# Phase 1 (first layernorm, QKV and linear attention) software pipeline deepened from three stages to four

A Trainium2 kernel in raw Bass, reviewed for correctness before it was run.

## The reference

~~~python
import numpy as np
import jax
import jax.numpy as jnp
def _softmax(x, axis=-1):
    return jax.nn.softmax(x, axis=axis)
def _gelu(x):
    return jax.nn.gelu(x, approximate=True)
def _silu(x):
    return jax.nn.silu(x)
def _sigmoid(x):
    return jax.nn.sigmoid(x)
def _layernorm(x, axis=-1, eps=1e-05):
    m = jnp.mean(x, axis=axis, keepdims=True)
    v = jnp.var(x, axis=axis, keepdims=True)
    return (x - m) / jnp.sqrt(v + eps)
def _scatter_add(tgt, idx, src, axis=0):
    return tgt.at[idx].add(src)
def _segment_sum(src, seg, n):
    return jax.ops.segment_sum(src, seg, n)
kernel_name = 'mk_decoder_preln_d1_seqx_r8_fc4bb7'
def setup_inputs(seed: int=0):
    np.random.seed(seed)
    _w = jnp.asarray
    def _rec_inputs():
        import jax
        import jax.numpy as jnp
        _rk = jax.random.key(seed)
        x = 0.0002417 + 0.9998 * jax.random.normal(jax.random.fold_in(_rk, 1), (32, 128, 128), jnp.float32)
        _lenS = 128 - jax.random.randint(jax.random.fold_in(_rk, 7), (32,), 0, max(1, 128 // 4) + 1, jnp.int32)
        _lenS2 = 77 - jax.random.randint(jax.random.fold_in(_rk, 8), (32,), 0, max(1, 77 // 4) + 1, jnp.int32)
        _ctx_1024P = jax.random.normal(jax.random.fold_in(_rk, 11), (32, 16, 128), jnp.float32)
        _ctx_1024c = jax.random.dirichlet(jax.random.fold_in(_rk, 511), 0.3 * jnp.ones((16,), jnp.float32), (32, 77))
        _ctx_1024t = jnp.einsum('bsk,bkd->bsd', _ctx_1024c, _ctx_1024P)
        _ctx_1024t = _ctx_1024t * jax.lax.rsqrt(jnp.mean(jnp.square(_ctx_1024t)) + 1e-12) * 0.953939
        ctx_1024 = 7.22013e-05 + 1.00017 * (_ctx_1024t + 0.3 * jax.random.normal(jax.random.fold_in(_rk, 611), (32, 77, 128), jnp.float32))
        return (x, ctx_1024)
    x, ctx_1024 = _rec_inputs()
    def _L0_attn_setup():
        import jax, jax.numpy as jnp
        import numpy as np
        FEATS = 128
        HEAD = 16
        HEAD_DIM = FEATS // HEAD
        EPS = 1e-12
        def _l2norm(t):
            n = jnp.sqrt(jnp.sum(t * t, axis=-1, keepdims=True))
            return t / jnp.maximum(n, EPS)
        key = jax.random.key(seed)
        ks = jax.random.split(key, 10)
        s = 0.02
        inp = {'x': jax.random.normal(ks[0], (4, 256, FEATS), dtype=jnp.float32), 'Wq': jax.random.normal(ks[1], (FEATS, FEATS), dtype=jnp.float32) * s, 'bq': jnp.zeros((FEATS,), dtype=jnp.float32), 'Wk': jax.random.normal(ks[2], (FEATS, FEATS), dtype=jnp.float32) * s, 'bk': jnp.zeros((FEATS,), dtype=jnp.float32), 'Wv': jax.random.normal(ks[3], (FEATS, FEATS), dtype=jnp.float32) * s, 'bv': jnp.zeros((FEATS,), dtype=jnp.float32), 'Wo': jax.random.normal(ks[4], (FEATS, FEATS), dtype=jnp.float32) * s, 'bo': jnp.zeros((FEATS,), dtype=jnp.float32), 'm': jnp.full((HEAD,), 0.5, dtype=jnp.float32)}
        return inp
    _L0_attn_all = _L0_attn_setup()
    _L0_attn_in = {k: v for k, v in _L0_attn_all.items() if k in ('Wq', 'bq', 'Wk', 'bk', 'Wv', 'bv', 'Wo', 'bo', 'm')}
    del _L0_attn_all
    def _L0_xattn_setup():
        import jax, jax.numpy as jnp
        import numpy as np
        EMBED = 128
        HEADS = 16
        HEAD_DIM = EMBED // HEADS
        EXP_DIM = 2 * HEAD_DIM
        def _feature_map(x, fm_w, fm_b):
            z = jnp.einsum('nshd,ed->nshe', x, fm_w) + fm_b
            return jnp.concatenate([jnp.exp(z), jnp.exp(-z)], axis=-1)
        key = jax.random.key(seed)
        ks = jax.random.split(key, 7)
        N, S = (4, 256)
        values = jax.random.normal(ks[0], (N, S, EMBED), dtype=jnp.float32)
        keys_ = jax.random.normal(ks[1], (N, S, EMBED), dtype=jnp.float32)
        query = jax.random.normal(ks[2], (N, S, EMBED), dtype=jnp.float32)
        fm_w = jnp.eye(HEAD_DIM, dtype=jnp.float32) + 0.02 * jax.random.normal(ks[3], (HEAD_DIM, HEAD_DIM), dtype=jnp.float32)
        fm_b = 0.02 * jax.random.normal(ks[4], (HEAD_DIM,), dtype=jnp.float32)
        fc_w = jax.random.normal(ks[5], (EMBED, HEADS * EXP_DIM), dtype=jnp.float32) * (1.0 / np.sqrt(HEADS * EXP_DIM))
        fc_b = jnp.zeros((EMBED,), dtype=jnp.float32)
        return {'values': values, 'keys': keys_, 'query': query, 'fm_w': fm_w, 'fm_b': fm_b, 'fc_w': fc_w, 'fc_b': fc_b}
    _L0_xattn_all = _L0_xattn_setup()
    _L0_xattn_in = {k: v for k, v in _L0_xattn_all.items() if k in ('fm_w', 'fm_b', 'fc_w', 'fc_b')}
    del _L0_xattn_all
    def _L0_ffn_setup():
        import jax, jax.numpy as jnp
        import numpy as np
        B, S, H = (2, 256, 128)
        N, F, SF, K = (16, 128, 512, 1)
        key = jax.random.key(seed)
        ks = jax.random.split(key, 7)
        std = 0.02
        return {'hidden_states': jax.random.normal(ks[0], (B, S, H), dtype=jnp.float32), 'router_w': jax.random.normal(ks[1], (N, H), dtype=jnp.float32) * std, 'gate_up_proj': jax.random.normal(ks[2], (N, H, 2 * F), dtype=jnp.float32) * std, 'down_proj': jax.random.normal(ks[3], (N, F, H), dtype=jnp.float32) * std, 'shared_gate_w': jax.random.normal(ks[4], (SF, H), dtype=jnp.float32) * std, 'shared_up_w': jax.random.normal(ks[5], (SF, H), dtype=jnp.float32) * std, 'shared_down_w': jax.random.normal(ks[6], (H, SF), dtype=jnp.float32) * std}
    _L0_ffn_all = _L0_ffn_setup()
    _L0_ffn_in = {k: v for k, v in _L0_ffn_all.items() if k in ('router_w', 'gate_up_proj', 'down_proj', 'shared_gate_w', 'shared_up_w', 'shared_down_w')}
    del _L0_ffn_all
    return {'x': x, 'ctx_1024': ctx_1024, 'L0_attn_Wq': _L0_attn_in['Wq'], 'L0_attn_bq': _L0_attn_in['bq'], 'L0_attn_Wk': _L0_attn_in['Wk'], 'L0_attn_bk': _L0_attn_in['bk'], 'L0_attn_Wv': _L0_attn_in['Wv'], 'L0_attn_bv': _L0_attn_in['bv'], 'L0_attn_Wo': _L0_attn_in['Wo'], 'L0_attn_bo': _L0_attn_in['bo'], 'L0_attn_m': _L0_attn_in['m'], 'L0_xattn_fm_w': _L0_xattn_in['fm_w'], 'L0_xattn_fm_b': _L0_xattn_in['fm_b'], 'L0_xattn_fc_w': _L0_xattn_in['fc_w'], 'L0_xattn_fc_b': _L0_xattn_in['fc_b'], 'L0_ffn_router_w': _L0_ffn_in['router_w'], 'L0_ffn_gate_up_proj': _L0_ffn_in['gate_up_proj'], 'L0_ffn_down_proj': _L0_ffn_in['down_proj'], 'L0_ffn_shared_gate_w': _L0_ffn_in['shared_gate_w'], 'L0_ffn_shared_up_w': _L0_ffn_in['shared_up_w'], 'L0_ffn_shared_down_w': _L0_ffn_in['shared_down_w']}
def reference(x, ctx_1024, L0_attn_Wq, L0_attn_bq, L0_attn_Wk, L0_attn_bk, L0_attn_Wv, L0_attn_bv, L0_attn_Wo, L0_attn_bo, L0_attn_m, L0_xattn_fm_w, L0_xattn_fm_b, L0_xattn_fc_w, L0_xattn_fc_b, L0_ffn_router_w, L0_ffn_gate_up_proj, L0_ffn_down_proj, L0_ffn_shared_gate_w, L0_ffn_shared_up_w, L0_ffn_shared_down_w):
    import jax
    import jax.numpy as jnp
    def _L0_attn_ref(x, Wq, bq, Wk, bk, Wv, bv, Wo, bo, m):
        import jax, jax.numpy as jnp
        import numpy as np
        FEATS = 128
        HEAD = 16
        HEAD_DIM = FEATS // HEAD
        EPS = 1e-12
        def _l2norm(t):
            n = jnp.sqrt(jnp.sum(t * t, axis=-1, keepdims=True))
            return t / jnp.maximum(n, EPS)
        b, n, f = x.shape
        def proj(W, bias):
            y = x @ W + bias
            return y.reshape(b, n, HEAD, HEAD_DIM).transpose(0, 2, 1, 3)
        q = _l2norm(proj(Wq, bq))
        k = _l2norm(proj(Wk, bk))
        v = proj(Wv, bv)
        sim = jnp.einsum('bhid,bhjd->bhij', q, k)
        sigma_m = jax.nn.sigmoid(m).reshape(1, HEAD, 1, 1)
        scaling = jnp.asarray(n, dtype=x.dtype) ** sigma_m
        attn = sim / scaling
        out = jnp.einsum('bhij,bhjd->bhid', attn, v)
        out = out.transpose(0, 2, 1, 3).reshape(b, n, f)
        return out @ Wo + bo
    def _L0_xattn_ref(values, keys, query, fm_w, fm_b, fc_w, fc_b):
        import jax, jax.numpy as jnp
        import numpy as np
        EMBED = 128
        HEADS = 16
        HEAD_DIM = EMBED // HEADS
        EXP_DIM = 2 * HEAD_DIM
        def _feature_map(x, fm_w, fm_b):
            z = jnp.einsum('nshd,ed->nshe', x, fm_w) + fm_b
            return jnp.concatenate([jnp.exp(z), jnp.exp(-z)], axis=-1)
        N, S, _ = query.shape
        v = values.reshape(N, -1, HEADS, HEAD_DIM)
        k = keys.reshape(N, -1, HEADS, HEAD_DIM)
        q = query.reshape(N, -1, HEADS, HEAD_DIM)
        v, k, q = (_feature_map(x, fm_w, fm_b) for x in (v, k, q))
        scores = jnp.einsum('nqhd,nkhd->nhqk', q, k) / jnp.sqrt(jnp.float32(EMBED))
        attn = jax.nn.softmax(scores, axis=-1)
        out = jnp.einsum('nhql,nlhd->nqhd', attn, v)
        out = out.reshape(N, S, HEADS * EXP_DIM)
        return out @ fc_w.T + fc_b
    def _L0_ffn_ref(hidden_states, router_w, gate_up_proj, down_proj, shared_gate_w, shared_up_w, shared_down_w):
        import jax, jax.numpy as jnp
        import numpy as np
        B, S, H = (2, 256, 128)
        N, F, SF, K = (16, 128, 512, 1)
        b, s, h = hidden_states.shape
        hidden = hidden_states.reshape(-1, h)
        t = hidden.shape[0]
        logits = hidden @ router_w.T
        top_vals, top_idx = jax.lax.top_k(logits, K)
        scores = jnp.full_like(logits, -jnp.inf)
        scores = scores.at[jnp.arange(t)[:, None], top_idx].set(top_vals)
        scores = jax.nn.sigmoid(scores.astype(jnp.float32)).astype(hidden.dtype)
        routed_in = hidden[None, :, :] * scores.T[:, :, None]
        gate_up = jnp.einsum('nth,nhf->ntf', routed_in, gate_up_proj)
        gate, up = jnp.split(gate_up, 2, axis=-1)
        routed_out = jnp.einsum('ntf,nfh->nth', up * jax.nn.silu(gate), down_proj)
        expert_sum = routed_out.sum(axis=0)
        shared = jax.nn.silu(hidden @ shared_gate_w.T) * (hidden @ shared_up_w.T) @ shared_down_w.T
        return (shared + expert_sum).reshape(b, s, h)
    x = x + _L0_attn_ref(_layernorm(x, axis=-1), L0_attn_Wq, L0_attn_bq, L0_attn_Wk, L0_attn_bk, L0_attn_Wv, L0_attn_bv, L0_attn_Wo, L0_attn_bo, L0_attn_m)
    x = x + _L0_xattn_ref(ctx_1024, ctx_1024, _layernorm(x, axis=-1), L0_xattn_fm_w, L0_xattn_fm_b, L0_xattn_fc_w, L0_xattn_fc_b)
    x = x + _L0_ffn_ref(_layernorm(x, axis=-1), L0_ffn_router_w, L0_ffn_gate_up_proj, L0_ffn_down_proj, L0_ffn_shared_gate_w, L0_ffn_shared_up_w, L0_ffn_shared_down_w)
    return x
_drawn_inputs = setup_inputs
def setup_inputs(seed=0):
    import zlib
    import numpy as np
    out = dict(_drawn_inputs(seed))
    spreads = {'L0_attn_bq': (0.0, 0.742),
     'L0_attn_bk': (0.0, 0.4),
     'L0_attn_bv': (0.0, 0.411),
     'L0_attn_bo': (0.0, 0.1),
     'L0_attn_m': (0.5, 0.6),
     'L0_xattn_fc_b': (0.0, 0.8)}
    factors = {'L0_attn_Wk': 3.65,
     'L0_attn_Wv': 4.106,
     'L0_ffn_router_w': 8.0,
     'L0_ffn_gate_up_proj': 8.0,
     'L0_ffn_down_proj': 8.0,
     'L0_ffn_shared_gate_w': 8.0,
     'L0_ffn_shared_up_w': 8.0,
     'L0_ffn_shared_down_w': 8.0}
    for name, (base, spread) in spreads.items():
        noise = np.random.default_rng([zlib.crc32(name.encode()), seed]).standard_normal(out[name].shape)
        drawn = base * np.exp(spread * noise) if base else spread * noise
        out[name] = jnp.asarray(drawn.astype(out[name].dtype))
    for name, factor in factors.items():
        out[name] = (out[name] * factor).astype(out[name].dtype)
    return out
~~~

## The kernel before

This version passed the check below.

Parts that the change does not touch are left out, as marked.

~~~python
import math
from contextlib import ExitStack
import concourse.bass as bass
from concourse import mybir
ALU = mybir.AluOpType
ACT = mybir.ActivationFunctionType
AX = mybir.AxisListType
F32 = mybir.dt.float32
BF16 = mybir.dt.bfloat16
I32 = mybir.dt.int32
U32 = mybir.dt.uint32
P = 128
HEADS, HD = 16, 8
EX = 2 * HD
HALF = HEADS // 2
LN_EPS, L2_EPS = 1e-5, 1e-12
PARTS = 3
Q_PART = (0, 0, 0, 1, 1, 2)
K_PART = (0, 1, 2, 0, 1, 0)
Q_RUNS = ((0, 0, 3), (3, 1, 2), (5, 2, 1))
K_RUNS = ((0, 0, 3), (3, 0, 2), (5, 0, 1))
ROWS = len(Q_PART) * EX
SHIFT_ROWS = ROWS + PARTS
def decoder_layer(nc, t, out):
    B, S, D = t["x"].shape
    KEYS = t["ctx_1024"].shape[1]
    EXPERTS, _, FF3 = t["expert_w"].shape
    FF = FF3 // 3
    SF = t["shared_gateT"].shape[1]
    CH = SF // P
    TOK = B * S
    JP = 4
    NG = B // JP
    GT = JP * S
    JK = JP * KEYS
    JA = 2
    NA = B // JA
    NBUF = 4
    RING = 8
    TILES = TOK // P + EXPERTS
    SLOTS = TILES * P
    ROW = D + 4
    assert S == D == P and FF == P and HEADS * HD == D and GT == 512
    SCORE_SCALE = float(D) ** -0.5
    UNITS = ((0, 6), (6, 11), (11, 16))
    with ExitStack() as ctx:
        def sb(name, shape, dt=F32):
            return ctx.enter_context(nc.sbuf_tensor(name, shape, dt))
        def arena(name, size):
            start = nc.sbuf_base
            ctx.enter_context(nc.sbuf_tensor(name, [P, size // 4], F32))
            def phase():
                at = [start]
                def place(n, shape, dt=F32):
                    tile = nc.alloc_sbuf_tensor_at(n, shape, dt, offset=at[0])
                    words = 1
                    for d in shape[1:]:
                        words *= d
                    at[0] += -(-words * mybir.dt.size(dt) // 32) * 32
                    assert at[0] <= start + size, (n, at[0] - start)
                    return tile
                return place
            return phase
        def sem(name):
            return ctx.enter_context(nc.semaphore(name))
        bank = [ctx.enter_context(nc.psum_tensor(f"bank{i}", [P, 512], F32)) for i in range(8)]
        qparts = nc.dram_tensor("qparts", (HEADS, EX, PARTS, TOK), BF16).ap()
        kparts = nc.dram_tensor("kparts", (PARTS, EX, HEADS, B * KEYS), BF16).ap()
        sorted_in = nc.dram_tensor("sorted_in", (SLOTS, ROW), F32).ap()
        routed = nc.dram_tensor("routed", (TOK + SLOTS, D), F32).ap()
# ... lines 71 to 109 left out
        for n in ("const_in", "weights_in", "fill_set", "carried", "filled", "cast", "map_ready", "esc", "esc_dve",
                  "inv_ready", "stat1", "mean1", "std1", "rstd1", "bias1", "xn1", "xT1p", "xT1", "qkvp", "qkv1",
                  "sq1", "ss1", "nrm1", "nmax1", "rn1", "qkn1", "qTp", "qT1", "kvp", "mt1", "mwp", "mw1", "yp",
                  "xb1", "x1", "stat2", "mean2", "std2", "rstd2", "bias2", "xn2", "xT2p", "xT2", "zqp", "qf", "qhi",
# ... lines 114 to 129 left out
        def seqs(tile, g, n=JP):
            return tile[:, bass.ds(g * n, n)]
        def is_first(g):
            return isinstance(g, int) and g == 0
        def wait_on_copy(v, semaphore, value):
            v.wait_ge(semaphore, value)
            v.tensor_copy(carrier[:], eps[:])
        CONSTS = [(ident, "ident"), (headmask, "headmask"), (signs, "signs"), (signcol, "signcol"),
# ... lines 138 to 141 left out
        ROWS_BCAST = [(bqkv[:, 0:D], "L0_attn_bq"), (bqkv[:, D:2 * D], "L0_attn_bk"),
                      (bqkv[:, 2 * D:3 * D], "L0_attn_bv"), (bo[:], "L0_attn_bo"), (fcb[:], "L0_xattn_fc_b")]
        LATE = [(fcw, "fc_wT"), (rw, "router_wT"), (sg, "shared_gateT"), (su, "shared_upT"), (sd, "shared_downT")]
        def ap_of(a):
            return a if isinstance(a, bass.AP) else a[:]
        def sp_phase0(sp):
            sp.dma_start(xs[:, 0:JP], x_seq(0)).then_inc(x_in[0], 16)
# ... lines 149 to 152 left out
        N_CONST = 16 * (len(CONSTS) + len(ROWS_BCAST))
        def dve_phase0(v):
            v.memset(eps[:], LN_EPS)
            v.memset(ones_b[:], 1.0)
            v.memset(vals[:], 1.0).then_inc(s["set"], 1)
            v.wait_ge(s["const_in"], N_CONST)
            v.tensor_copy(ident_b[:], ident[:]).then_inc(s["cast"], 1)
            v.tensor_copy(before[:], before_f[:]).then_inc(s["cast"], 1)
            v.tensor_tensor(map_w[:], map_w[:], signs[:], ALU.mult).then_inc(s["map_ready"], 1)
            v.tensor_tensor(map_b[:, 1:2], map_b[:, 0:1], signcol[:], ALU.mult).then_inc(s["map_ready"], 1)
            v.wait_ge(s["esc"], 1)
            v.tensor_scalar(inv_scale[:, 1:2], inv_scale[:, 0:1], 1.0, None, ALU.add).then_inc(s["esc_dve"], 1)
            v.wait_ge(s["esc_dve"], 1)
            v.reciprocal(inv_scale[:, 2:3], inv_scale[:, 1:2]).then_inc(s["esc_dve"], 1)
        def act_phase0(a):
            a.wait_ge(s["const_in"], N_CONST)
            a.activation(inv_scale[:, 0:1], m_col[:], ACT.Exp, scale=-1.0).then_inc(s["esc"], 1)
            a.wait_ge(s["esc_dve"], 2)
            a.activation(inv_scale[:, 3:4], inv_scale[:, 2:3], ACT.Exp, scale=-math.log(float(S))).then_inc(s["inv_ready"], 1)
        def x_seq(g):
            return t["x"][bass.ds(g * JP, JP)].rearrange("b p f -> p b f")
        qkv = [sb(f"qkv{i}", [P, JP, 3 * D]) for i in range(2)]
        ctx_s = [sb(f"ctx{i}", [KEYS, JP, D]) for i in range(2)]
        early = arena("early", 32768)
        sb1 = early()
        ln_stats = [sb1(f"ln_stats{k}", [P, JP, 6]) for k in range(2)]
        ln_mv = [sb1(f"ln_mv{k}", [P, JP, 2]) for k in range(2)]
        ln_std = [sb1(f"ln_std{k}", [P, JP]) for k in range(2)]
        ln_rstd = [sb1(f"ln_rstd{k}", [P, JP]) for k in range(2)]
        ln_bias = [sb1(f"ln_bias{k}", [P, JP]) for k in range(2)]
        xnT = [sb1(f"xnT{i}", [P, GT]) for i in range(2)]
        sq = sb1("sq", [P, JP, 2 * D])
        ss = sb1("ss", [P, JP * 2 * HEADS])
        nrm = sb1("nrm", [P, JP * 2 * HEADS])
        rn = sb1("rn", [P, JP * 2 * HEADS])
        qT = sb1("qT", [P, GT])
        mt = sb1("mt", [P, GT])
        mw = sb1("mw", [P, GT])
        xn2 = [sb1(f"xn2_{i}", [P, JP, D]) for i in range(2)]
        def sp_phase1(sp):
            sp.dma_start(seqs(xs, 1), x_seq(1)).then_inc(x_in[1], 16)
            with sp.Fori(1, NG // 2) as g2:
                for par in range(2):
                    sp.wait_ge(x_in[par], g2 * 16)
                    sp.dma_start(seqs(xs, g2 * 2 + par), x_seq(g2 * 2 + par)).then_inc(x_in[par], 16)
        def loop1(eng, step):
            step((0, 0, 0), None, None)
            step((1, 1, 0), (0, 0, 0), None)
            with eng.Fori(0, NG // 2 - 1) as g2:
                step((g2 * 2 + 2, 0, g2 + 1), (g2 * 2 + 1, 1, g2), (g2 * 2, 0, g2))
                step((g2 * 2 + 3, 1, g2 + 1), (g2 * 2 + 2, 0, g2 + 1), (g2 * 2 + 1, 1, g2))
            step(None, (NG - 1, 1, NG // 2 - 1), (NG - 2, 0, NG // 2 - 1))
            step(None, None, (NG - 1, 1, NG // 2 - 1))
        def x_of(g, j):
            return xs[:, bass.ds(g * JP + j, 1)].rearrange("p o f -> p (o f)")
        def dve_phase1(v):
            def statistics(g, k, stat, mean):
                for j in range(JP):
                    i = v.bn_stats(ln_stats[k][:, j], x_of(g, j))
                i.then_inc(s[stat], 1)
                wait_on_copy(v, s[stat], g + 1)
                for j in range(JP):
                    i = v.bn_aggr(ln_mv[k][:, j], ln_stats[k][:, j])
                i.then_inc(s[mean], 1)
            def scale_and_bias(g, k, std_s, rstd_s, bias_s):
                v.wait_ge(s[std_s], g + 1)
                v.reciprocal(ln_rstd[k][:], ln_std[k][:]).then_inc(s[rstd_s], 1)
                v.wait_ge(s[rstd_s], g + 1)
                v.scalar_tensor_tensor(out=ln_bias[k][:], in0=ln_mv[k][:, :, 0], scalar=-1.0, in1=ln_rstd[k][:],
                                       op0=ALU.mult, op1=ALU.mult).then_inc(s[bias_s], 1)
            def step(front, middle, back):
                if front:
                    g, par, g2 = front
                    v.wait_ge(x_in[par], g2 * 16 + 16)
                    statistics(g, 0, "stat1", "mean1")
                if middle:
                    g, par, _ = middle
                    v.wait_ge(s["sq1"], g + 1)
                    v.tensor_reduce(ss[:], sq[:].rearrange("p j (h d) -> p (j h) d", d=HD), AX.X, ALU.add).then_inc(s["ss1"], 1)
                if front:
                    scale_and_bias(front[0], 0, "std1", "rstd1", "bias1")
                if middle:
                    v.wait_ge(s["nrm1"], g + 1)
                    v.tensor_scalar(nrm[:], nrm[:], L2_EPS, None, ALU.max).then_inc(s["nmax1"], 1)
                    v.wait_ge(s["nmax1"], g + 1)
                    v.reciprocal(rn[:], nrm[:]).then_inc(s["rn1"], 1)
                if back:
                    g, par, _ = back
                    v.wait_ge(s["yp"], g + 1)
                    v.wait_ge(s["xb1"], g + 1)
                    x_g = seqs(xs, g).rearrange("p j f -> p (j f)")
                    v.tensor_tensor(x_g, bank[7][:], x_g, ALU.add).then_inc(s["x1"], 1)
                    wait_on_copy(v, s["x1"], g + 1)
                    statistics(g, 1, "stat2", "mean2")
                    scale_and_bias(g, 1, "std2", "rstd2", "bias2")
                if front:
                    g, par, _ = front
                    for j in range(JP):
                        v.wait_ge(s["qkvp"], g * JP + (j + 1))
                        v.tensor_tensor(qkv[par][:, j], bank[1 + j][:, 0:3 * D], bqkv[:], ALU.add).then_inc(s["qkv1"], 1)
                if middle:
                    g, par, _ = middle
                    v.wait_ge(s["kvp"], g + 1)
                    v.scalar_tensor_tensor(out=mt[:].rearrange("p (j f) -> p j f", j=JP),
                                           in0=bank[6][:].rearrange("p (j f) -> p j f", j=JP), scalar=inv_scale[:, 3:4],
                                           in1=headmask[:].rearrange("p (o f) -> p o f", o=1).broadcast_to([P, JP, P]),
                                           op0=ALU.mult, op1=ALU.mult).then_inc(s["mt1"], 1)
            v.wait_ge(s["inv_ready"], 1)
            loop1(v, step)
        def act_phase1(a):
            def deviation(g, k, mean, std_s):
                a.wait_ge(s[mean], g + 1)
                a.activation(ln_std[k][:], ln_mv[k][:, :, 1], ACT.Sqrt, bias=eps[:]).then_inc(s[std_s], 1)
            def normalise(g, k, bias_s, dst, done):
                a.wait_ge(s[bias_s], g + 1)
                for j in range(JP):
                    i = a.activation(dst[:, j], x_of(g, j), ACT.Identity, scale=ln_rstd[k][:, j:j + 1], bias=ln_bias[k][:, j:j + 1])
                i.then_inc(s[done], 1)
            def step(front, middle, back):
                if middle:
                    g, par, _ = middle
                    a.wait_ge(s["qkv1"], g * JP + JP)
                    a.activation(sq[:], qkv[par][:, :, 0:2 * D], ACT.Square).then_inc(s["sq1"], 1)
                if front:
                    deviation(front[0], 0, "mean1", "std1")
                if middle:
                    a.wait_ge(s["ss1"], g + 1)
                    a.activation(nrm[:], ss[:], ACT.Sqrt).then_inc(s["nrm1"], 1)
                if front:
                    g, par, _ = front
                    normalise(g, 0, "bias1", xn[par], "xn1")
                    a.wait_ge(s["xT1p"], g + 1)
                    a.copy(xnT[par][:], bank[0][:]).then_inc(s["xT1"], 1)
                if back:
                    g, par, _ = back
                    deviation(g, 1, "mean2", "std2")
                    normalise(g, 1, "bias2", xn2[par], "xn2")
                if middle:
                    g = middle[0]
                    a.wait_ge(s["qTp"], g + 1)
                    a.copy(qT[:], bank[5][:]).then_inc(s["qT1"], 1)
                if back:
                    g = back[0]
                    a.wait_ge(s["xT2p"], g + 1)
                    a.copy(xT[:, bass.ds(g * GT, GT)], bank[0][:]).then_inc(s["xT2"], 1)
                if middle:
                    g = middle[0]
                    a.wait_ge(s["mwp"], g + 1)
                    a.copy(mw[:], bank[6][:]).then_inc(s["mw1"], 1)
            a.wait_ge(s["set"], 1)
            loop1(a, step)
        def pool_phase1(p):
            def step(front, middle, back):
                if middle:
                    g, par, _ = middle
                    p.wait_ge(s["rn1"], g + 1)
                    for j in range(JP):
                        qk = qkv[par][:, j, 0:2 * D].rearrange("p (h d) -> p h d", d=HD)
                        r = rn[:, j * 2 * HEADS:(j + 1) * 2 * HEADS].rearrange("p (h o) -> p h o", o=1).broadcast_to([P, 2 * HEADS, HD])
                        p.tensor_tensor(qk, qk, r, ALU.mult).then_inc(s["qkn1"], 1)
                if front:
                    g = front[0]
                    p.wait_ge(s["xn1"], g + 1)
                    p.tensor_tensor(seqs(xs, g), seqs(xs, g),
                                    bo[:].rearrange("p (o f) -> p o f", o=1).broadcast_to([P, JP, D]), ALU.add).then_inc(s["xb1"], 1)
            p.wait_ge(s["const_in"], N_CONST)
            loop1(p, step)
        def pe_phase1(pe):
            def step(front, middle, back):
                if back:
                    g = back[0]
                    pe.wait_ge(s["qT1"], g + 1)
                    pe.wait_ge(s["mw1"], g + 1)
                    for j in range(JP):
                        i = pe.matmul(bank[7][:, j * P:(j + 1) * P], qT[:, j * P:(j + 1) * P], mw[:, j * P:(j + 1) * P],
                                      start=True, stop=True)
                    i.then_inc(s["yp"], 1)
                if front:
                    g, par, _ = front
                    pe.wait_ge(s["xn1"], g + 1)
                    for j in range(JP):
                        i = pe.transpose(bank[0][:, j * P:(j + 1) * P], xn[par][:, j], ident[:])
                    i.then_inc(s["xT1p"], 1)
                    pe.wait_ge(s["xT1"], g + 1)
                    for j in range(JP):
                        pe.matmul(bank[1 + j][:, 0:3 * D], xnT[par][:, j * P:(j + 1) * P], wqkv[:],
                                  start=True, stop=True).then_inc(s["qkvp"], 1)
                if middle:
                    g, par, _ = middle
                    for j in range(JP):
                        pe.wait_ge(s["qkn1"], g * JP + (j + 1))
                        i = pe.transpose(bank[5][:, j * P:(j + 1) * P], qkv[par][:, j, 0:D], ident[:])
                        if j == JP - 1:
                            i.then_inc(s["qTp"], 1)
                        i = pe.matmul(bank[6][:, j * P:(j + 1) * P], qkv[par][:, j, 2 * D:3 * D], qkv[par][:, j, D:2 * D],
                                      start=True, stop=True)
                    i.then_inc(s["kvp"], 1)
                if back:
                    g, par, _ = back
                    pe.wait_ge(s["xn2"], g + 1)
                    for j in range(JP):
                        i = pe.transpose(bank[0][:, j * P:(j + 1) * P], xn2[par][:, j], ident[:])
                    i.then_inc(s["xT2p"], 1)
                if middle:
                    g = middle[0]
                    pe.wait_ge(s["mt1"], g + 1)
                    for j in range(JP):
                        i = pe.matmul(bank[6][:, j * P:(j + 1) * P], mt[:, j * P:(j + 1) * P], wo[:], start=True, stop=True)
                    i.then_inc(s["mwp"], 1)
            pe.wait_ge(s["const_in"], N_CONST)
            loop1(pe, step)
        sb2 = early()
        ctxT = sb2("ctxT_s", [P, JK])
        qf = [[qkv[par][:].rearrange("p j f -> p (j f)")[:, hf * GT:(hf + 1) * GT] for hf in range(2)] for par in range(2)]
# ... lines 367 to 370 left out
        res_k = [sb2(f"res_k{hf}", [P, JK]) for hf in range(2)]
        def loop2(eng, body):
            for par in range(2):
                body(par, par, 0)
            with eng.Fori(1, NG // 2) as g2:
                for par in range(2):
                    body(g2 * 2 + par, par, g2)
        def sp_phase2(sp, prefetch):
            def ctx_load(g, par):
                sp.dma_start(ctx_s[par][:], t["ctx_1024"][bass.ds(g * JP, JP)].rearrange("b p f -> p b f")).then_inc(c_in[par], 16)
            for par in range(2):
                ctx_load(par, par)
            def body(g, par, g2):
                for hf in range(2):
                    heads = slice(hf * HALF, (hf + 1) * HALF)
# ... lines 386 to 389 left out
                for hf in range(2):
                    heads = slice(hf * HALF, (hf + 1) * HALF)
                    sp.wait_ge(s["qlo"], g * 2 + (hf + 1))
                    sp.dma_start(qparts[heads, :, :, bass.ds(g * GT, GT)].rearrange("h e a t -> (h e) a t"),
                                 qpart[par][hf][:]).then_inc(q_sent[par][hf], 16)
            with sp.Fori(0, NG // 2 - 1) as g2:
                for par in range(2):
                    sp.wait_ge(s["ctxTp"], g2 * 2 + (par + 1))
                    ctx_load(g2 * 2 + par + 2, par)
                    body(g2 * 2 + par, par, g2)
            all_sent(sp, NG // 2 - 1)
            for par in range(2):
# ... lines 402 to 408 left out
        def pe_phase2(pe):
            def body(g, par, g2):
                first = is_first(g)
                pe.wait_ge(c_in[par], g2 * 16 + 16)
                for j in range(JP):
                    i = pe.transpose(bank[0][:, j * KEYS:(j + 1) * KEYS], ctx_s[par][:, j], ident[0:KEYS, 0:KEYS])
                i.then_inc(s["ctxTp"], 1)
                pe.wait_ge(s["ctxT"], g + 1)
                if not first:
                    pe.wait_ge(s["khi"], g * 2)
                for hf in range(2):
                    pe.matmul(bank[1 + hf][:, 0:JK], map_w[:, hf], ctxT[:], start=True, stop=True).then_inc(s["zkp"], 1)
                if not first:
                    pe.wait_ge(s["qhi"], g * 2)
                for hf in range(2):
                    pe.matmul(bank[3 + hf][:], map_w[:, hf], xT[:, bass.ds(g * GT, GT)],
                              start=True, stop=True).then_inc(s["zqp"], 1)
                pe.wait_ge(s["kf"], g * 2 + 2)
                if not first:
                    pe.wait_ge(s["v_ready"], g * 2)
                for hf in range(2):
# ... lines 430 to 435 left out
        def act_phase2(a):
            def features(g, par, g2, hf, z, f, part, zp, f_done, hi_done, lo, sent, loads):
                a.wait_ge(s[zp], g * 2 + (hf + 1))
                if not (isinstance(g, int) and g < 2):
                    a.wait_ge(s[lo], g * 2 + (hf - 3))
                a.activation(f, z, ACT.Exp, bias=map_b[:, 1:2]).then_inc(s[f_done], 1)
                if not (isinstance(g, int) and g < 2):
                    a.wait_ge(sent, g2 * (16 * loads))
                a.activation(part[:, 0], z, ACT.Exp, bias=map_b[:, 1:2]).then_inc(s[hi_done], 1)
            def body(g, par, g2):
                a.wait_ge(s["ctxTp"], g + 1)
                a.copy(ctxT[:], bank[0][:, 0:JK]).then_inc(s["ctxT"], 1)
                for hf in range(2):
                    features(g, par, g2, hf, bank[1 + hf][:, 0:JK], kf[par][hf], kpart[par][hf],
                             "zkp", "kf", "khi", "klo", k_sent[par][hf], PARTS)
                for hf in range(2):
                    features(g, par, g2, hf, bank[3 + hf][:], qf[par][hf], qpart[par][hf],
                             "zqp", "qf", "qhi", "qlo", q_sent[par][hf], 1)
                a.wait_ge(s["vp"], g + 1)
                for jj in range(2):
                    a.copy(vals[:, bass.ds(g * JP + 2 * jj, 2), :, 0:EX],
                           bank[5 + jj][0:KEYS].rearrange("p (j h e) -> p j h e", j=2, e=EX)).then_inc(s["v_ready"], 1)
            a.wait_ge(s["map_ready"], 2)
            loop2(a, body)
        def dve_phase2(v):
            def body(g, par, g2):
                if not is_first(g):
                    v.wait_ge(s["qlo"], g * 2)
# ... lines 464 to 473 left out
        def pool_phase2(p):
            def body(g, par, g2):
                if not is_first(g):
                    p.wait_ge(s["klo"], g * 2)
# ... lines 478 to 507 left out
        LOADS = 16 * (len(Q_PART) + len(K_RUNS))
        def loop3(eng, body, step_a):
            step_a(0, 0, 0)
            step_a(1, 1, 0)
            body(0, 0, 0)
            with eng.Fori(0, NA // NBUF - 1) as g4:
                for r in range(NBUF):
                    body(g4 * NBUF + (r + 1), (r + 1) % NBUF, g4 + (r + 1) // NBUF)
            for g in range(NA - NBUF + 1, NA):
                body(g, g % NBUF, g // NBUF)
        def is_last(g, n=0):
            return isinstance(g, int) and g >= NA - n
        def load_parts(sp, g, r):
            for at, part, n in Q_RUNS:
                for i in range(n):
                    sp.dma_start(qst[r][(at + i) * EX:(at + i + 1) * EX],
                                 qparts[:, :, part, bass.ds(g * JA * S, JA * S)].rearrange("h e t -> e h t")).then_inc(parts_in[r], 16)
            for at, part, n in K_RUNS:
                sp.dma_start(kst[r][at * EX:(at + n) * EX],
                             kparts[part:part + n, :, :, bass.ds(g * JA * KEYS, JA * KEYS)].rearrange("a e h t -> (a e) h t")).then_inc(parts_in[r], 16)
        def sp_phase3(sp):
            def shift(g, r):
                sp.wait_ge(s["mT"], g + 1)
                for j in range(JA):
                    at = j * (PARTS + 1) * HEADS
                    sp.dma_start(qst[r][ROWS:SHIFT_ROWS, :, j * S:(j + 1) * S], mT[r % 2][at:at + PARTS * HEADS]).then_inc(m_in[r], 16)
            def step_a(g, r, gb):
                if g == 0:
# ... lines 536 to 546 left out
        def pe_phase3(pe):
# ... lines 548 to 601 left out
            def av_lhs(g, r, j, h):
                return vcur[(r % 2) * JA + j][:, h]
            def tail(g, j):
                def t1():
# ... lines 606 to 614 left out
                def t3():
# ... lines 616 to 618 left out
                    i.then_inc(s["fcp"], 1)
                return [t1, t2, t3]
            def body(g, r, gb):
                pe.wait_ge(m_in[r], gb * (16 * JA) + 16 * JA)
                first = is_first(g)
                more = not is_last(g, 2)
                rn_, gn = (r + 2) % NBUF, (gb if r < 2 else gb + 1)
                def ahead(j):
                    def f(u):
# ... lines 628 to 631 left out
                        if more and u < len(UNITS):
                            scores(g + 2, rn_, j, u)
                    return f
                attend(g, r, 0, [] if first else tail(g - 1, 1), ahead(0))
                attend(g, r, 1, tail(g, 0), ahead(1))
            pe.wait_ge(s["ones_rows"], 1 + NBUF)
# ... lines 638 to 642 left out
        def dve_phase3(v):
# ... lines 644 to 652 left out
            def parts(g):
                v.wait_ge(s["amax"], g * (3 * JA) + 3 * JA)
                v.tensor_scalar(mx[:], mx[:], -1.0, None, ALU.mult).then_inc(s["neg"], 1)
                v.wait_ge(s["neg"], g + 1)
                v.tensor_copy(mpart[:, :, 0], mx[:]).then_inc(s["mhi"], 1)
# ... lines 658 to 680 left out
            def body(g, r, gb):
                first = is_first(g)
                more = not is_last(g, 2)
                for j in range(JA):
                    back = None if (first and j == 0) else ((g - 1, 1) if j == 0 else (g, 0))
                    if more:
                        maxima(g + 2, j * 3)
                        maxima(g + 2, j * 3 + 1)
                    if back:
                        tail(*back, 1)
                    if more:
                        maxima(g + 2, j * 3 + 2)
                    v.wait_ge(s["avp"], g * (4 * JA) + (4 * j + 4))
                    v.tensor_copy(avs[:], bank[4][:]).then_inc(s["avs"], 1)
                    if back:
                        tail(*back, 2)
                if more:
                    parts(g + 2)
# ... lines 699 to 702 left out
        def act_phase3(a):
            def copy_shift(g, r):
                a.wait_ge(s["mTp"], g + 1)
                a.copy(mT[r % 2][:], bank[5][:, 256:256 + S // 2].bitcast(BF16)).then_inc(s["mT"], 1)
            def step_a(g, r, gb):
                if g == 0:
                    copy_shift(g, r)
            def body(g, r, gb):
                first = is_first(g)
                for j in range(JA):
                    back = None if (first and j == 0) else (g * JA + j - 1)
                    for u in range(4):
                        n = j * 4 + u
                        a.wait_ge(s["bp"], g * (4 * JA) + (n + 1))
                        if not (first and n < 2):
                            a.wait_ge(s["avp"], g * (4 * JA) + (n - 1))
                        a.activation(prob[u % 2][:].rearrange("p c t -> p (c t)"), bank[2 + u % 2][0:KEYS], ACT.Exp,
                                     scale=SCORE_SCALE).then_inc(s["expd"], 1)
                        if j == 0 and u == 2 and not is_last(g, 1):
                            copy_shift(g + 1, (r + 1) % NBUF)
                        if u == 3 and back is not None:
                            a.wait_ge(s["t2p"], back + 1)
                            a.copy(avnT[:], bank[7][:, 0:2 * P]).then_inc(s["t2"], 1)
            loop3(a, body, step_a)
            a.wait_ge(s["t2p"], B)
            a.copy(avnT[:], bank[7][:, 0:2 * P]).then_inc(s["t2"], 1)
        def pool_phase3(p):
            p.wait_ge(s["v_ready"], 2 * NG)
# ... lines 731 to 735 left out
            p.tensor_tensor(xs[:], xs[:], fcb[:].rearrange("p (o f) -> p o f", o=1).broadcast_to([P, B, D]),
                            ALU.add).then_inc(s["xb2"], 1)
            with p.Fori(1, B // (2 * JA)) as i:
                for k in range(2 * JA):
                    p.wait_ge(s["avp"], i * (4 * 2 * JA) + (4 * (k + 1) - 4 * 2 * JA))
                    copy_values(i * (2 * JA) + k, k)
        sb4 = late()
        N_LG = B * EXPERTS
# ... lines 744 to 777 left out
        def bc(ap, n):
            return ap.rearrange("p (m o) -> p m o", o=1).broadcast_to([P, ap.shape[1], n])
        def rep(ap, n):
            return ap.rearrange("p (o m) -> p o m", o=1).broadcast_to([P, n, ap.shape[1]])
        def dve_phase4(v):
            def step(i):
# ... lines 784 to 823 left out
            v.wait_ge(s["escore"], 1)
            step(v.tensor_scalar(esc[:], score[:], 1.0, None, ALU.add))
            v.reciprocal(posf[:], esc[:]).then_inc(s["sc_ready"], 1)
            gated(0, 1)
# ... lines 828 to 833 left out
            gated(0, 2)
            first, last = tot3[:, :, 0], cum3[:, :, B - 1]
            step(v.tensor_tensor(cnt[:], last, first, ALU.subtract))
            step(v.tensor_scalar(cnt[:], cnt[:], float(P - 1), None, ALU.add))
            step(v.tensor_copy(cnt_i[:], cnt[:]))
            step(v.tensor_scalar(cnt_i[:], cnt_i[:], 7, None, ALU.logical_shift_right))
            step(v.tensor_copy(tiles_f[:], cnt_i[:]))
            step(v.tensor_tensor_scan(out=tile_end[:], data0=onesf[:, 0:EXPERTS], data1=tiles_f[:], initial=0.0,
                                      op0=ALU.mult, op1=ALU.add))
            step(v.tensor_tensor(adj[:], tile_end[:], tiles_f[:], ALU.subtract))
            step(v.scalar_tensor_tensor(out=adj[:], in0=adj[:], scalar=float(P), in1=first, op0=ALU.mult, op1=ALU.subtract))
            gated(0, 3)
            step(v.tensor_tensor(tot3, tot3, bc(adj[:], B), ALU.add))
# ... lines 847 to 853 left out
            step(v.tensor_reduce(owner_f[:], owner_w[:], AX.X, ALU.add))
            step(v.tensor_scalar(owner_f[:], owner_f[:], float(EXPERTS - 1), None, ALU.min))
            v.tensor_copy(owner[:], owner_f[:]).then_inc(s["etile"], 1)
            for c in range(1, CH):
                gated(1, c)
                if c == 1:
                    add_down(0, 0)
            with v.Fori(1, NG // 2) as g2:
                for k in range(2):
                    for c in range(CH):
                        gated(g2 * 2 + k, c)
                        if c == 1:
                            add_down(g2 * 2 + (k - 1), 1 - k)
            add_down(NG - 1, 1)
            def mul(n, r):
                v.wait_ge(s["tsilu"], n + 1)
                v.tensor_tensor(t_act[r % 2][:], bank[2 + r % 2][:, P:2 * P], t_sg[r % 2][:], ALU.mult).then_inc(s["tact"], 1)
            def leave(n, r, k):
                v.wait_ge(s["tyd"], n + 1)
                if not (isinstance(n, int) and n < RING):
                    v.wait_ge(t_out[r], k * 16)
                v.tensor_copy(t_no[r][:], t_row[r][:, D:D + 1].bitcast(I32))
# ... lines 876 to 885 left out
        BK_GATE, BK_UP, BK_DOWN = (0, 1), (2, 7), (3, 4)
        BK_LOGITS, BK_LG = (2, 5), 6
        BK_RANK, BK_COUNT = 5, 6
        SCALED = -(-B // (2 * CH - 1))
        def loop_shared(eng, body):
            body(0, 0)
            body(1, 1)
            with eng.Fori(1, NG // 2) as g2:
                for k in range(2):
                    body(g2 * 2 + k, k)
        def last_tile(n, lead):
            return isinstance(n, int) and n >= TILES - lead
        def loop_tiles(eng, body):
            for n in range(RING):
                body(n, n, 0)
            with eng.Fori(1, TILES // RING - 1) as k:
                for r in range(RING):
                    body(k * RING + r, r, k)
            for n in range(TILES - RING, TILES):
                body(n, n % RING, n // RING)
        def act_phase4(a):
            a.wait_ge(s["mean3"], 1)
            a.activation(std[:], mv[:, :, 1], ACT.Sqrt, bias=eps[:]).then_inc(s["std3"], 1)
            for i in range(NG + 1):
                if i < NG:
                    a.wait_ge(s["hTp"], i + 1)
                    a.copy(xT[:, i * GT:(i + 1) * GT], bank[i % 2][:]).then_inc(s["hT"], 1)
                if i >= 1:
                    a.wait_ge(s["lgp"], i)
                    if i >= 3:
                        a.wait_ge(s["lgtp"], i - 2)
                    a.copy(lgT[(i - 1) % 2][:], bank[BK_LOGITS[i % 2]][0:EXPERTS]).then_inc(s["lgT"], 1)
            a.wait_ge(s["lg"], 1)
            a.activation(score[:], esc[:], ACT.Exp, scale=-1.0).then_inc(s["escore"], 1)
            def shared(g, par):
                for c in range(CH):
# ... lines 922 to 924 left out
                    a.activation(s_g[c % 2][:], bank[BK_GATE[c % 2]][:], ACT.Silu).then_inc(s["silu"], 1)
                    if isinstance(g, int):
                        n = g * CH + c
                        if n == 1:
# ... lines 929 to 933 left out
            def turned(n, r):
                a.wait_ge(s["tTp"], n + 1)
                a.copy(t_hT[r % 2][:], bank[0 + r % 2][:, 0:P]).then_inc(s["tT"], 1)
            def gated(n, r):
                a.wait_ge(s["tgup"], n + 1)
# ... lines 939 to 957 left out
        def pool_phase4(p):
# ... lines 959 to 968 left out
            for b in range(B):
                p.indirect_dma_start(out=sorted_in, out_offset=bass.IndirectOffsetOnAxis(ap=pos[:, b:b + 1].bitcast(U32), axis=0),
                                     in_=h_rows[:, b], in_offset=None).then_inc(s["scat"], 16)
            def body(n, r, k):
                if not is_first(n):
# ... lines 974 to 976 left out
                p.indirect_dma_start(out=routed, out_offset=bass.IndirectOffsetOnAxis(ap=t_no[r][:].bitcast(U32), axis=0),
                                     in_=t_y[r][:], in_offset=None).then_inc(t_out[r], 16)
            loop_tiles(p, body)
        def pe_phase4(pe):
# ... lines 981 to 1118 left out
def kernel(**inputs):
# ... lines 1120 to 1123 left out
    B, S, D = x.shape
# ... lines 1125 to 1132 left out
    arrays["fm_wT"] = np.tile(fm_w.T, (HEADS, 2 * HALF * 2)).reshape(P, 2, P)
    arrays["fm_b"] = np.tile(np.asarray(inputs["L0_xattn_fm_b"]), HEADS).reshape(P, 1)
# ... lines 1135 to 1150 left out
    arrays["expert_no"] = np.tile(np.arange(experts, dtype=f32), (P, 1))
    arrays["tile_no"] = np.tile(np.arange(tiles, dtype=f32), (P, 1))
# ... lines 1153 to 1156 left out
    for name, a in arrays.items():
        a = np.ascontiguousarray(a)
        feed[f"in_{name}"] = a
        t[name] = nc.dram_tensor(f"in_{name}", a.shape, mybir.dt.from_np(a.dtype), kind="ExternalInput").ap()
    out = nc.dram_tensor("out_x", (B, S, D), F32, kind="ExternalOutput").ap()
# ... lines 1162 to 1165 left out
~~~

## The change

The change splits the old front stage of phase 1. Layernorm statistics and normalisation of a group now run one step before its transpose and QKV projection, so TensorE finds its normalised input ready at the start of a step. `loop1` gets a `group`/`at` generator that emits a three-step prologue, a `Fori` of two steps per trip and a four-step drain. On ScalarE the copy of the transposed activations moves to the head of the step, so the QKV matmuls start earlier.

~~~diff
--- before.py
+++ after.py
@@ -195,15 +195,22 @@
                 for par in range(2):
                     sp.wait_ge(x_in[par], g2 * 16)
                     sp.dma_start(seqs(xs, g2 * 2 + par), x_seq(g2 * 2 + par)).then_inc(x_in[par], 16)
         def loop1(eng, step):
-            step((0, 0, 0), None, None)
-            step((1, 1, 0), (0, 0, 0), None)
-            with eng.Fori(0, NG // 2 - 1) as g2:
-                step((g2 * 2 + 2, 0, g2 + 1), (g2 * 2 + 1, 1, g2), (g2 * 2, 0, g2))
-                step((g2 * 2 + 3, 1, g2 + 1), (g2 * 2 + 2, 0, g2 + 1), (g2 * 2 + 1, 1, g2))
-            step(None, (NG - 1, 1, NG // 2 - 1), (NG - 2, 0, NG // 2 - 1))
-            step(None, None, (NG - 1, 1, NG // 2 - 1))
+            def group(g2, k):
+                if isinstance(g2, int):
+                    g = g2 * 2 + k
+                    return (g, g % 2, g // 2) if 0 <= g < NG else None
+                return (g2 * 2 + k, k % 2, g2 + k // 2)
+            def at(g2, k):
+                step(group(g2, k + 3), group(g2, k + 2), group(g2, k + 1), group(g2, k))
+            for i in range(-3, 0):
+                at(0, i)
+            with eng.Fori(0, NG // 2 - 2) as g2:
+                at(g2, 0)
+                at(g2, 1)
+            for i in range(NG - 4, NG):
+                at(0, i)
         def x_of(g, j):
             return xs[:, bass.ds(g * JP + j, 1)].rearrange("p o f -> p (o f)")
         def dve_phase1(v):
             def statistics(g, k, stat, mean):
@@ -219,19 +226,19 @@
                 v.reciprocal(ln_rstd[k][:], ln_std[k][:]).then_inc(s[rstd_s], 1)
                 v.wait_ge(s[rstd_s], g + 1)
                 v.scalar_tensor_tensor(out=ln_bias[k][:], in0=ln_mv[k][:, :, 0], scalar=-1.0, in1=ln_rstd[k][:],
                                        op0=ALU.mult, op1=ALU.mult).then_inc(s[bias_s], 1)
-            def step(front, middle, back):
-                if front:
-                    g, par, g2 = front
+            def step(first, front, middle, back):
+                if first:
+                    g, par, g2 = first
                     v.wait_ge(x_in[par], g2 * 16 + 16)
                     statistics(g, 0, "stat1", "mean1")
                 if middle:
                     g, par, _ = middle
                     v.wait_ge(s["sq1"], g + 1)
                     v.tensor_reduce(ss[:], sq[:].rearrange("p j (h d) -> p (j h) d", d=HD), AX.X, ALU.add).then_inc(s["ss1"], 1)
-                if front:
-                    scale_and_bias(front[0], 0, "std1", "rstd1", "bias1")
+                if first:
+                    scale_and_bias(first[0], 0, "std1", "rstd1", "bias1")
                 if middle:
                     v.wait_ge(s["nrm1"], g + 1)
                     v.tensor_scalar(nrm[:], nrm[:], L2_EPS, None, ALU.max).then_inc(s["nmax1"], 1)
                     v.wait_ge(s["nmax1"], g + 1)
@@ -267,23 +274,25 @@
                 a.wait_ge(s[bias_s], g + 1)
                 for j in range(JP):
                     i = a.activation(dst[:, j], x_of(g, j), ACT.Identity, scale=ln_rstd[k][:, j:j + 1], bias=ln_bias[k][:, j:j + 1])
                 i.then_inc(s[done], 1)
-            def step(front, middle, back):
+            def step(first, front, middle, back):
+                if front:
+                    g, par, _ = front
+                    a.wait_ge(s["xT1p"], g + 1)
+                    a.copy(xnT[par][:], bank[0][:]).then_inc(s["xT1"], 1)
                 if middle:
                     g, par, _ = middle
                     a.wait_ge(s["qkv1"], g * JP + JP)
                     a.activation(sq[:], qkv[par][:, :, 0:2 * D], ACT.Square).then_inc(s["sq1"], 1)
-                if front:
-                    deviation(front[0], 0, "mean1", "std1")
+                if first:
+                    deviation(first[0], 0, "mean1", "std1")
                 if middle:
                     a.wait_ge(s["ss1"], g + 1)
                     a.activation(nrm[:], ss[:], ACT.Sqrt).then_inc(s["nrm1"], 1)
-                if front:
-                    g, par, _ = front
+                if first:
+                    g, par, _ = first
                     normalise(g, 0, "bias1", xn[par], "xn1")
-                    a.wait_ge(s["xT1p"], g + 1)
-                    a.copy(xnT[par][:], bank[0][:]).then_inc(s["xT1"], 1)
                 if back:
                     g, par, _ = back
                     deviation(g, 1, "mean2", "std2")
                     normalise(g, 1, "bias2", xn2[par], "xn2")
@@ -301,25 +310,25 @@
                     a.copy(mw[:], bank[6][:]).then_inc(s["mw1"], 1)
             a.wait_ge(s["set"], 1)
             loop1(a, step)
         def pool_phase1(p):
-            def step(front, middle, back):
+            def step(first, front, middle, back):
                 if middle:
                     g, par, _ = middle
                     p.wait_ge(s["rn1"], g + 1)
                     for j in range(JP):
                         qk = qkv[par][:, j, 0:2 * D].rearrange("p (h d) -> p h d", d=HD)
                         r = rn[:, j * 2 * HEADS:(j + 1) * 2 * HEADS].rearrange("p (h o) -> p h o", o=1).broadcast_to([P, 2 * HEADS, HD])
                         p.tensor_tensor(qk, qk, r, ALU.mult).then_inc(s["qkn1"], 1)
-                if front:
-                    g = front[0]
+                if first:
+                    g = first[0]
                     p.wait_ge(s["xn1"], g + 1)
                     p.tensor_tensor(seqs(xs, g), seqs(xs, g),
                                     bo[:].rearrange("p (o f) -> p o f", o=1).broadcast_to([P, JP, D]), ALU.add).then_inc(s["xb1"], 1)
             p.wait_ge(s["const_in"], N_CONST)
             loop1(p, step)
         def pe_phase1(pe):
-            def step(front, middle, back):
+            def step(first, front, middle, back):
                 if back:
                     g = back[0]
                     pe.wait_ge(s["qT1"], g + 1)
                     pe.wait_ge(s["mw1"], g + 1)
~~~

## The check

The check is the build for the chip, then a run in the instruction-level simulator with its race detector on. The run must end, and the outputs must be finite and agree with the reference within bounds. The ways it can end:

A. it passes
B. a data race: two accesses to the same memory (SBUF, PSUM or DRAM) that nothing orders, a PSUM bank conflict among them
C. a semaphore race: a wait that different increments can meet, or an increment or clear that is not ordered with a wait and can change what the wait sees
D. deadlock or hang: instructions wait on each other for ever, whether the build finds the cycle, the simulator stops, or the run times out
E. NaN or inf turns up in an output or on the way
F. wrong values: finite, but they differ from the reference by more than the check allows
G. a read of memory that was never written or still holds another tile's data, or an access out of bounds
H. the build refuses the kernel: no space, an operand or instruction that the hardware rules do not allow, or a check of the builder such as low-precision accumulation
I. the chip stops the program with an error

## The review, before the run

Numbers: B=32, JP=4, so NG=8. Call a step i; it handles first=i+3, front=i+2, middle=i+1, back=i.

**Trip counts.** The prologue runs i=-3..-1, `Fori(0, 2)` with two steps per trip runs i=0..3, and the drain runs i=4..7. Each stage therefore sees groups 0..7 exactly once. Parities and `g2 + k // 2` are right, so the `x_in[par]` wait of `g2 * 16 + 16` matches the loads. All other thresholds are per group and unchanged.

**Banks 1–4 (QKV), least trusted.** PE writes `bank[1 + j]` after `pe.wait_ge(s["xT1"], g + 1)`. DVE reads it in the `qkv1` add. PE has no wait on `qkv1`, so reuse of the banks rests on a transitive chain.

- Old chain: ACT ran `a.wait_ge(s["qkv1"], g * JP + JP)` for the middle group before `normalise` and the `xT1` copy of the next front group. `xT1` therefore implied that the previous group's banks had been read.
- New order: the `xT1` copy stands ahead of that wait, and `xn1` comes from the preceding step. The old chain is gone.
- Steps i>=0: another chain remains. In step i-1 DVE issues the `qkv1` adds of group i+1 and then `mt1` of group i. PE waits on that `mt1` before `mwp`, which precedes its step i matmuls. These steps are safe.
- Step -1: PE writes group 1 into banks 1–4, while DVE reads group 0 from them in step -2. Step -2 has no middle, so there is no `mt1`. Step -1 has no back, so there is no `mw1` wait.
- In step -1, before its group 1 QKV matmuls, PE waits only for `xn1>=2` and `xT1>=2`. `xn1=2` follows `bias1=2`, which DVE issues before its group 0 `qkv1` adds. ACT produces `xT1=2` from `xT1p>=2` alone and only afterwards waits for `qkv1>=4`.
- Nothing therefore orders PE's group 1 writes after DVE's group 0 reads.

In time the gap is probably positive. Four transposes and a 512-column ACT copy lie between the last group 0 matmul and the first group 1 write. Values would likely be right, but a detector that follows semaphore order should report the pair. The Trainium skill's PSUM page says TensorE and VectorE on the same bank and quadrant must be semaphore-guarded, since the chip does not arbitrate.

**Bank 0.** `xn1` no longer implies that the previous `xT2` copy is done. However, PE's top-of-step `mw1>=back+1` wait covers it, because ACT issues the `xT2` copy before the `mw` copy in the same step. The `xT2` transposes follow the `xT1` wait. Safe.

**Banks 5, 6, 7.** Banks 5 and 6 are guarded by the `qT1`/`mw1` waits. For bank 7, `mw1` follows `mean2` of the previous back group, hence its `x1`. Safe.

**`xn[par]`.** ACT overwrites group g-2's buffer after waiting for `xT1p` of g-1. Safe.

**`ln_*[0]`.** ACT waits for `xT1p` of g before `deviation(g+1)`, so `std1` implies that `normalise(g)` finished before DVE rewrites `ln_rstd` and `ln_bias`. Safe.

**`qkv[par]`, `sq`, `rn`, `nrm`, `qT`, `mt`, `mw`.** The front/middle/back spacing is unchanged. DVE's `kvp` wait precedes the next rewrite of `qkv[par]`. Safe.

**`xs`.** Pool's `bo` add waits for `xn1`, which follows both readers. DVE's back stage waits for `xb1` and `yp`. Safe.

**Deadlock.** At step i, ACT's leading `xT1p` wait needs PE's front, which needs only step i-1 products (`qT1`, `mw1`, `xn1`). The remaining waits of a step follow one consistent order across the engines. No cycle.

**Numerics, uninitialised reads, build.** The arithmetic, operands and allocations shown are unchanged, and every buffer is written before it is read.

Chances: A 0.13, B 0.80, C 0.01, D 0.02, E 0.01, F 0.01, G 0.01, H 0.005, I 0.005.

Forecast: B

## The result

The version failed with a data race.

~~~text
PsumBankConflict: PSUM bank conflict (core 0): PE WRITE(bank1) and the earlier DVE READ(bank1) both use PSUM bank 1, partitions 0-31, and nothing orders them: the earlier instruction is DVE instruction #32 and engine PE is only synchronized with DVE instructions through #31. Two engines may not access one 2048-byte PSUM bank within the same 32-partition quadrant at the same time, reads included and whether or not their bytes overlap (here partitions 0-127 on DVE and 0-127 on PE): the bank is one single-ported RAM per partition and the hardware does not arbitrate. On trn2 the NEFF runs to completion and NRT reports TRAINIUM_NC_ERROR_TYPE_PSUM_COLLISION (NRT_EXEC_COMPLETED_WITH_ERR, code 1004), a colliding read can return corrupted data and a colliding Activation or DVE write is mostly dropped; measured for every pairing of a PE write, an Activation read or write and a DVE read or write in one block, clean across quadrants and across banks. Order the two with a semaphore wait, or put them on different banks. (neuron-cc's scheduler fences such pairs, in a pass concourse does not run; Tile serializes the accesses to each PSUM bank.)
Prior Instruction I-3845 : DVE TensorTensor wait:S[qkvp]>=1 out=[dt.float32@qkv0_set:[[1536, 128], [1, 384]]] in=[dt.float32@bank1_set:[[512, 128], [1, 384]], dt.float32@bqkv_set:[[384, 128], [1, 384]]] op=AluOpType.add  update:S[qkv1]++1
Current Instruction I-1509 :  PE Matmult wait:S[xT1]>=2 out=[dt.float32@bank1_set:[[512, 128], [1, 384]]] in=[dt.float32@wqkv_set:[[384, 128], [1, 384]], dt.float32@xnT1_60_set:[[512, 128], [1, 128]]] start_tensor_calc=True stop_tensor_calc=True tile_size=(128, 128) tile_position=(0, 0)  update:S[qkvp]++1
~~~

## The repair

A later version passed the same check. Against the failing version:

~~~diff
--- before.py
+++ after.py
@@ -297,19 +297,19 @@
                     deviation(g, 1, "mean2", "std2")
                     normalise(g, 1, "bias2", xn2[par], "xn2")
                 if middle:
                     g = middle[0]
                     a.wait_ge(s["qTp"], g + 1)
                     a.copy(qT[:], bank[5][:]).then_inc(s["qT1"], 1)
                 if back:
                     g = back[0]
                     a.wait_ge(s["xT2p"], g + 1)
-                    a.copy(xT[:, bass.ds(g * GT, GT)], bank[0][:]).then_inc(s["xT2"], 1)
+                    a.copy(xT[:, bass.ds(g * GT, GT)], bank[7][:]).then_inc(s["xT2"], 1)
                 if middle:
                     g = middle[0]
                     a.wait_ge(s["mwp"], g + 1)
                     a.copy(mw[:], bank[6][:]).then_inc(s["mw1"], 1)
             a.wait_ge(s["set"], 1)
             loop1(a, step)
         def pool_phase1(p):
             def step(first, front, middle, back):
                 if middle:
@@ -337,36 +337,38 @@
                                       start=True, stop=True)
                     i.then_inc(s["yp"], 1)
                 if front:
                     g, par, _ = front
                     pe.wait_ge(s["xn1"], g + 1)
                     for j in range(JP):
                         i = pe.transpose(bank[0][:, j * P:(j + 1) * P], xn[par][:, j], ident[:])
                     i.then_inc(s["xT1p"], 1)
                     pe.wait_ge(s["xT1"], g + 1)
+                    if not is_first(g):
+                        pe.wait_ge(s["qkv1"], g * JP)
                     for j in range(JP):
                         pe.matmul(bank[1 + j][:, 0:3 * D], xnT[par][:, j * P:(j + 1) * P], wqkv[:],
                                   start=True, stop=True).then_inc(s["qkvp"], 1)
                 if middle:
                     g, par, _ = middle
                     for j in range(JP):
                         pe.wait_ge(s["qkn1"], g * JP + (j + 1))
                         i = pe.transpose(bank[5][:, j * P:(j + 1) * P], qkv[par][:, j, 0:D], ident[:])
                         if j == JP - 1:
                             i.then_inc(s["qTp"], 1)
                         i = pe.matmul(bank[6][:, j * P:(j + 1) * P], qkv[par][:, j, 2 * D:3 * D], qkv[par][:, j, D:2 * D],
                                       start=True, stop=True)
                     i.then_inc(s["kvp"], 1)
                 if back:
                     g, par, _ = back
                     pe.wait_ge(s["xn2"], g + 1)
                     for j in range(JP):
-                        i = pe.transpose(bank[0][:, j * P:(j + 1) * P], xn2[par][:, j], ident[:])
+                        i = pe.transpose(bank[7][:, j * P:(j + 1) * P], xn2[par][:, j], ident[:])
                     i.then_inc(s["xT2p"], 1)
                 if middle:
                     g = middle[0]
                     pe.wait_ge(s["mt1"], g + 1)
                     for j in range(JP):
                         i = pe.matmul(bank[6][:, j * P:(j + 1) * P], mt[:, j * P:(j + 1) * P], wo[:], start=True, stop=True)
                     i.then_inc(s["mwp"], 1)
             pe.wait_ge(s["const_in"], N_CONST)
             loop1(pe, step)
~~~

## Which parts matter

Each of these was run through the same check:

- only the part of the repair at lines 306 to 306 (from `a.copy(xT[:, bass.ds(g * GT, GT)], bank[0][:]).then_inc(s["xT2"], 1)`) of the failing version: failed with a data race, as before
- only the part of the repair at lines 346 to 346 (from `for j in range(JP):`) of the failing version: passed the check
- only the part of the repair at lines 363 to 363 (from `i = pe.transpose(bank[0][:, j * P:(j + 1) * P], xn2[par][:, j], ident[`) of the failing version: failed with a data race, as before

## Why

**The fault.** PE's QKV matmuls write `bank[1 + j]`, and DVE's `qkv1` adds read it. PE never waited on `qkv1` itself. Before the change the order came through ACT. In a step, ACT executed `a.wait_ge(s["qkv1"], g * JP + JP)` for the middle group and only later copied `xnT` for the front group. `xT1` of a group thus implied that the previous group's adds had finished.

The change moves the `xT1` copy to the head of ACT's step, ahead of that wait. It also normalises a group one step earlier, so `xn1` does not carry the order either.

**The exposed place.** Number the steps as `at(0, i)` does.

- In step -2, DVE handles `first` = group 1 and then `front` = group 0. It issues `statistics` and `scale_and_bias` for group 1, and after them the four adds that read group 0 from banks 1–4.
- ACT's `normalise` of group 1 waits for `bias1` = 2, which precedes those adds, and then raises `xn1` to 2.
- In step -1, PE waits for `xn1` >= 2 and transposes. ACT's first action in that step is to wait for `xT1p` >= 2 and copy, which makes `xT1` 2. ACT waits for `qkv1` >= 4 only after that.
- PE then passes `xT1` >= 2 and writes group 1 into bank 1. Nothing it has waited for comes after DVE's group 0 add.

**The count in the message.** `dve_phase0` issues 9 engine instructions. Steps -3 and -2 each issue 4 `bn_stats`, 1 carrier copy, 4 `bn_aggr`, 1 `reciprocal` and 1 `scalar_tensor_tensor`, which is 11. The sum is 9 + 22 = 31, so #31 is the instruction that raises `bias1` to 2. #32 is the first group 0 add, with `wait:S[qkvp]>=1`. This matches "only synchronized with DVE instructions through #31", and `wait:S[xT1]>=2` marks the PE matmul as group 1's.

From step 0 on, another chain holds. DVE issues `mt1` of the middle group after the front group's adds in the same step, and PE waits on that `mt1` before `mwp`, hence before the next step. Step -2 has no middle, so no `mt1` exists to cover step -1. The gap is one prologue step. The message names bank 1; by the same reading banks 2–4 are exposed there too.

**The repair.** The curing lines are `if not is_first(g):` and `pe.wait_ge(s["qkv1"], g * JP)`, placed before the matmuls. For group 1 the wait is `qkv1` >= 4, meaning all four group 0 adds are done. This is a real ordering between reader and writer and does not merely silence the check. It adds no cycle, since those adds belong to the previous step. The run with this part alone passed. From step 0 on, by the chain above, the wait is redundant.

Moving the `xT2` transposes and their copy from bank 0 to bank 7 changes nothing in steps -2 and -1, which have no back group, so by reading it does not order the reported pair. Each half alone failed with a data race, as before. A half alone also makes ACT read a different bank from the one PE wrote, so neither half is a usable change by itself. The two halves together without the wait were not run. Since the wait alone passes, the move is not needed for this check. The runs do not show what it is for.

**Not settled.** No run shows whether the two accesses would overlap in time.

## On a chip

It can do harm, because the Trainium skill's PSUM page reports that a TensorE write meeting a VectorE read in one bank and quadrant raises `PSUM_COLLISION` (status 1004), and that the read mostly returns wrong data. That needs the accesses to overlap; here four transposes and an ACT copy stand between the group 0 matmuls and the group 1 write, and no measured timing shows whether they meet.

## The review in hindsight

The review forecast B and named the pair the tool reported: PE's group 1 write to banks 1–4 against DVE's group 0 read. The deciding step was to ask what `xT1` still implied after its copy had moved: "ACT produces `xT1=2` from `xT1p>=2` alone and only afterwards waits for `qkv1>=4`." It closed the other route as well by noting that `bias1=2` is issued before the group 0 adds, which is exactly the #31 to #32 boundary in the message.

It also did not stop at the steady state. It found the `mt1` chain that protects steps 0 and later, then checked whether that chain exists in the prologue, where "Step -2 has no middle". Its finding that bank 0 was safe agrees with the run in which the `qkv1` wait alone passed and bank 0 stayed shared.

The remark that "the gap is probably positive" in time is an estimate that no run supports or refutes. The forecast of B does not rest on it.

## What to carry to other kernels

When a wait and a signal on one engine change places, list every buffer whose reuse relied on that signal implying that wait, and look for the order each one has left. In a software pipeline, check this separately for each prologue and drain step: a chain through another stage vanishes where that stage is absent. For a PSUM bank written by one engine and read by another, check what orders each rewrite after the earlier read; the repair states that order with the writer's direct wait on the reader's own semaphore.
